# A change to a kernel

A Trainium2 kernel in raw Bass. Each change is traced through the code before it is run; then its result is given, and at the end why.

## The inputs

From the reference program:

~~~python
kernel_name = 'mk_xattn_ffn_d1_seqx_r2_272f84'
~~~

The reference program's inputs, by name, type and shape:

~~~text
x: float32 [2, 1024, 2048]
ctx_4096: float32 [2, 2048, 2048]
L0_xattn_x1_scale: float32 [1]
L0_xattn_x1_zp: float32 [1]
L0_xattn_x2_scale: float32 [1]
L0_xattn_x2_zp: float32 [1]
L0_ffn_W_base: float32 [2048, 2048]
L0_ffn_b_base: float32 [2048]
L0_ffn_W_router: float32 [8, 2048]
L0_ffn_lora_A: float32 [8, 16, 2048]
L0_ffn_lora_B: float32 [8, 2048, 16]
~~~

## The kernel

This version passes the check below. Parts that the changes do not touch are left out, as marked.

~~~python
import concourse.bass as bass
from concourse import mybir
from contextlib import ExitStack
FP32 = mybir.dt.float32
FP16 = mybir.dt.float16
I32 = mybir.dt.int32
U8 = mybir.dt.uint8
ALU = mybir.AluOpType
ACT = mybir.ActivationFunctionType
AX = mybir.AxisListType
P = 128
BATCH = 2
TOKENS = 1024
D = 2048
KT = D // P
JT = D // P
CH = 512
NC = TOKENS // CH
W3 = 342
NCH = 3
QW = NCH * W3
PAIR = 2 * P
FOURS = [(0, PAIR, 2), (PAIR, PAIR, 4), (2 * PAIR, PAIR, 6), (3 * PAIR, QW - 3 * PAIR, 8)]
THREES = [(0, W3, 3), (W3, W3, 6), (2 * W3, W3, 8)]
def pieces(n):
    return FOURS if n < 3 else THREES
def last(n):
    return len(pieces(n)) - 1
RING = 4
NQ = 3
TT = TOKENS // P
E, R = 8, 16
AR = E * R + E
AR1 = AR + 1
EPS = 1e-5
ROUND = 1.5 * 2.0 ** 23
SQRT_D = 46.0
SCALING = 2.0
HALF = KT // 2
PAIRS = KT // 2
STEPS = BATCH * JT
GROUPS = [[0, 1, 2]] + [[n] for n in range(3, JT)] + [[JT, JT + 1]] + [[n] for n in range(JT + 2, STEPS)]
ORDER = [(0, 0), (1, 0), (0, 1), (1, 1), (2, 0), (2, 1)] + [(n, c) for c in (2, 3) for n in range(3)]
ORDER += [(n, c) for g in GROUPS[1:] for c in range(NCH) for n in g]
POS = {nc_: i for i, nc_ in enumerate(ORDER)}
ROWS = BATCH * TT
LN_GROUPS = [(0, 1), (1, 1), (2, 1), (3, 2), (5, 2), (7, 1), (8, 2), (10, 2), (12, 2), (14, 2)]
LN_OF = {t0 + m: (g, m) for g, (t0, w) in enumerate(LN_GROUPS) for m in range(w)}
STATS_AT = {3: 11, 6: 12, 7: 13, 9: 14, 11: 15}
SCALE_AT = {4: 7, 8: 8, 12: 9}
STD_AT = {3: 7, 7: 8, 11: 9}
BYTES_AT = {3: 10, 5: 11, 7: 12, 9: 13, 11: 14, 13: 15}
POOL_ROWS = [2, 4, 6, 9]
POOL_AT = {0: 2, 1: 4, 2: 6, 4: 9}
LOAD_AT = {3: 11, 6: 12, 8: 13, 10: 14, 12: 15}
FOLD_AT = {JT: (0,), JT + 2: (1, 2), JT + 3: (3,), JT + 4: (4,), JT + 5: (5,), JT + 6: (6,), JT + 7: (7,)}
ON_ACT = [0, 1] + list(range(4, STEPS, 2))
ON_DVE = [n for n in range(STEPS) if n not in ON_ACT]
EXPONENT = 0x7F800000
UNITS = JT // 2
PRODUCTS = 7
HOLES = 4
W_SLOTS = 10
PLAIN = NC * JT
DIFF_AT = [2, 3, 4, 6, 7, 8, 10, 11]
FIRST_MADE = {12: (0, 1), 13: (2, 3), 14: (4,), 15: (5, 6)}
MADE = [(0, 0, 1), (1, 1, 1), (4, 2, 4), (2, 2, 4), (3, 0, 4), (5, 1, 1), (6, 3, 4)]
SUMS = (2, 3, 4, 5)
MADE_AT = {p: k for k, (p, _, _) in enumerate(MADE)}
QUARTERS = [(0, 0), (1, 1), (0, 1), (1, 0)]
TAKES = 7
QUARTER_AT = [0, 3, 5, 6]
FREED = [0, 1, 2, 3, 5, 6, 7]
def xattn_ffn(nc, x, xT, ctx, s1, z1, s2, z2, w_t, w_n, bias, ar, b_t, outT):
    es = ExitStack()
    with es:
        base = (nc.sbuf_base + 31) // 32 * 32
        at = {"top": base}
        def take(name, nbytes):
            at[name] = at["top"]
            at["top"] += (nbytes + 31) // 32 * 32
            return at[name]
        def place(name, shape, dtype, offset):
            return nc.alloc_sbuf_tensor_at(name, shape, dtype, offset=offset)
        def small(name, shape, dtype=FP32):
            n = 1
            for d in shape[1:]:
                n *= d
            return place(name, shape, dtype, take(name, n * (2 if dtype == FP16 else 4)))
        XB = [take(f"xb{b}", JT * 2 * TOKENS * 2) for b in range(BATCH)]
        Q = take("q", KT * QW * 2)
        C = take("c", 2 * KT * P * 4)
        CR = take("cr", NQ * KT * P * 2)
        CU = take("cu", KT * P)
        ACC = take("acc", TOKENS * 4)
        XT = take("xt", 3 * TOKENS * 4)
        x2p = [place(f"x2p{b}", [P, JT, 2, TOKENS], FP16, XB[b]) for b in range(BATCH)]
        q1T = [place("q1T0", [P, KT, QW], FP16, XB[1]), place("q1T1", [P, KT, QW], FP16, Q)]
        ROW_AT = [XB[0], XB[1] + KT * QW * 2]
        ROW_SLOTS = [7, 2]
        rows = [[place(f"rows{b}_{s}", [P, D], FP32, ROW_AT[b] + s * D * 4) for s in range(ROW_SLOTS[b])] for b in range(BATCH)]
        q1u = [[place(f"q1u{b}_{s}", [P, D], U8, ROW_AT[b] + ROW_SLOTS[b] * D * 4 + s * D) for s in range(2)] for b in range(BATCH)]
# ... lines 103 to 108 stand in the diff
        xt = [place(f"xt{s}", [P, TOKENS], FP32, XT + s * TOKENS * 4) for s in range(3)]
        acc = place("acc", [P, TOKENS], FP32, ACC)
        ar_p = [small(f"ar_p{s}", [P, KT, AR1], FP16) for s in range(2)]
        w_p = [[place(f"w_p{s}_{h}", [P, KT, P], FP16, Q + (2 * s + h) * KT * P * 2) for h in range(2)] for s in range(2)]
        w_f = [place(f"w_f{s}", [P, HALF, P], FP32, Q + 4 * KT * P * 2 + s * HALF * P * 4) for s in range(2)]
        w_r = [place("w_r0", [P, D // 2], FP32, Q + 4 * KT * P * 2 + 2 * HALF * P * 4), place("w_r1", [P, D // 2], FP32, at["ar_p0"])]
        gt = place("gt", [P, TT, E, E], FP32, C)
        eq = place("eq", [P, TT, E, E], FP32, C + CH * 4)
        h_wide = place("h_wide", [P, P], FP32, C + CH * 4)
        cent = place("cent", [P, TT, E, R], FP32, C + 2 * CH * 4)
        natT = place("natT", [3 * TT, BATCH, P], FP32, C + 4 * CH * 4)
        logit = place("logit", [P, TT, E], FP32, C + 4 * CH * 4 + BATCH * P * 4)
        rank = place("rank", [P, TT, E], FP32, C + 4 * CH * 4 + BATCH * P * 4 + TT * E * 4)
        ex = place("ex", [P, TT, E], FP32, C + 4 * CH * 4 + BATCH * P * 4 + 2 * TT * E * 4)
        xd = [place(f"xd{s}", [P, TOKENS], FP32, C + s * TOKENS * 4) for s in range(2)]
        xd_p = [place(f"xd_p{s}", [P, 2, TOKENS], FP16, C + (2 + s) * TOKENS * 4) for s in range(2)]
        w_q = [place(f"w_q{s}", [P, 2, CH], FP32, C + s * 2 * CH * 4) for s in range(4)]
        rstdB = place("rstdB", [P, TOKENS], FP32, CR)
        meanB = place("meanB", [P, TOKENS], FP32, CR + TOKENS * 4)
        shiftB = place("shiftB", [P, TOKENS], FP32, CR + 2 * TOKENS * 4)
        HW_AT = [CU, XT]
        hwT = [[place(f"hwT{b}_{h}", [P, TOKENS], FP16, HW_AT[b] + h * TOKENS * 2) for h in range(2)] for b in range(BATCH)]
        TAIL = CU + 2 * TOKENS * 2
        b_f = [place(f"b_f{s}", [P, P], FP32, TAIL + s * P * 4) for s in range(2)]
        b_p = [[place(f"b_p{s}_{h}", [P, P], FP16, TAIL + 2 * P * 4 + (2 * s + h) * P * 2) for h in range(2)] for s in range(2)]
        U_AT = [Q + 7 * CH * 8, Q + 7 * CH * 8 + CH * 4, XT + 2 * CH * 4, XT + 3 * CH * 4]
        u = [place(f"u{s}", [P, CH], FP32, U_AT[s]) for s in range(4)]
        sq = [place(f"sq{s}", [P, CH], FP32, XT + (4 + s) * CH * 4) for s in range(2)]
        SLOT_AT = [Q + n * CH * 8 for n in (6, 4, 5, 0, 1, 2)]
        w_slot = [place(f"w_slot{s}", [P, 2, 2, CH], FP16, SLOT_AT[s]) for s in range(W_SLOTS - HOLES)]
        p1c = place("p1c", [P, CH], FP32, Q + 3 * CH * 8)
        u2 = place("u2", [P, CH], FP32, Q + 3 * CH * 8 + CH * 4)
        u3 = place("u3", [P, CH], FP32, CU)
        ct = place("ct", [P, CH], FP32, CU + CH * 4)
        ident16 = small("ident16", [P, P], FP16)
        identF = small("identF", [P, P])
        ones16 = small("ones16", [P, P], FP16)
        onesF = small("onesF", [P, 1])
        stats = [small(f"stats{s}", [P, 4, 6]) for s in range(2)]
        mv = [small(f"mv{s}", [P, 2, 2]) for s in range(2)]
        mean1 = small("mean1", [P, BATCH * TT])
        std1 = small("std1", [P, BATCH * TT])
        lnt = [small(f"lnt{s}", [P, 7, 2]) for s in range(2)]
        eps = small("eps", [P, 1])
        par = small("par", [P, 24])
        asum = small("asum", [P, AR])
        nat = small("nat", [P, 2, BATCH * TT])
        nv = small("nv", [P, BATCH, 8, TT])
        bnd = small("bnd", [P, TT])
        red = small("red", [P, 4])
        spread = small("spread", [P, 2 * P])
        colt = small("colt", [P, 2])
        lower = small("lower", [P, E, E])
        tile1 = small("tile1", [P, 2, TT])
        bias_s = small("bias_s", [P, JT])
        wst = small("wst", [P, 2, 2, 4])
        w_max = small("w_max", [P, 2])
        w_exp = small("w_exp", [P, 2, 2])
        wsc = small("wsc", [P, JT, 2, 2])
        wsum = small("wsum", [P, JT])
        lsc = small("lsc", [P, 4])
        lsc2 = small("lsc2", [P, 2, 2])
        usc = small("usc", [P, 2, 5])
        xsT = small("xsT", [P, 1])
        h_max = small("h_max", [P, 2])
        h_exp = small("h_exp", [P, 2])
        hsc = small("hsc", [P, BATCH, 2])
        assert at["top"] <= nc.sbuf_usable_end, (at["top"], nc.sbuf_usable_end)
        def pc(i):
            return par[:, i:i + 1]
        S1, Z1, S2, Z2 = pc(0), pc(1), pc(2), pc(3)
        IS1, IS2, C1, C2, D1, D2 = pc(4), pc(5), pc(6), pc(7), pc(8), pc(9)
        RC1, RC2, LO1, HI1, LO2, HI2 = pc(10), pc(11), pc(12), pc(13), pc(14), pc(15)
        S12, ND1S, ND2S, DDS, YB = pc(16), pc(17), pc(18), pc(19), pc(20)
        T0, T1, T2 = pc(21), pc(22), pc(23)
        xs = small("xs", [P, 2, 2])
        asc = small("asc", [P, 2])
        assert at["top"] <= nc.sbuf_usable_end, (at["top"], nc.sbuf_usable_end)
        pair = [es.enter_context(nc.psum_tensor(f"pair{i}", [P, 2 * CH], FP32)) for i in range(4)]
        bank = [pair[i // 2][:, (i % 2) * CH:(i % 2 + 1) * CH] for i in range(8)]
        scratch = nc.dram_tensor("scratch", [8, P], FP32, kind="Internal").ap()
        x_kept = nc.dram_tensor("x_kept", [JT, P, TOKENS], FP32, kind="Internal").ap()
        xd_kept = nc.dram_tensor("xd_kept", [JT, P, 2, TOKENS], FP16, kind="Internal").ap()
        nat_rows = nc.dram_tensor("nat_rows", [BATCH, 3, TOKENS], FP32, kind="Internal").ap()
        def sem(name):
            return es.enter_context(nc.semaphore(name))
        par_landed = sem("par_landed")
        par_wide = sem("par_wide")
        par_turned = sem("par_turned")
        par_copied = sem("par_copied")
        par_step = sem("par_step")
        half_landed = sem("half_landed")
        const_ready = sem("const_ready")
        ones_set = sem("ones_set")
        rows_landed = [[sem(f"rows_landed{b}_{s}") for s in range(ROW_SLOTS[b])] for b in range(BATCH)]
        ln_stat = sem("ln_stat")
        ln_newton = sem("ln_newton")
        ln_var = sem("ln_var")
        ln_std = sem("ln_std")
        ln_scale = sem("ln_scale")
# ... lines 209 to 214 stand in the diff
        bound_turned = sem("bound_turned")
        xscale_ready = sem("xscale_ready")
        ctx_landed = [sem(f"ctx_landed{s}") for s in range(2)]
        ctx_bytes = sem("ctx_bytes")
        ctx_ready_act = sem("ctx_ready_act")
        ctx_ready_dve = sem("ctx_ready_dve")
        col_ready = sem("col_ready")
        col_added = sem("col_added")
        xt_landed = [sem(f"xt_landed{s}") for s in range(3)]
        x_stored = [sem(f"x_stored{s}") for s in range(3)]
        y_ready = sem("y_ready")
        y_taken = sem("y_taken")
        hi_done = sem("hi_done")
        sq_done = sem("sq_done")
        lo_done = sem("lo_done")
        acc_done = sem("acc_done")
        stat_ready = sem("stat_ready")
        fold_step = sem("fold_step")
        fold_ready = sem("fold_ready")
        ar_landed = sem("ar_landed")
        ar_max = sem("ar_max")
        ar_scaled = sem("ar_scaled")
        ar_hi = sem("ar_hi")
        ar_lo = sem("ar_lo")
        ar_summed = sem("ar_summed")
        asum_ready = sem("asum_ready")
        h_ready = sem("h_ready")
        nat_step = sem("nat_step")
        nat_std = sem("nat_std")
        route_step = sem("route_step")
        route_exp = sem("route_exp")
        hw_ready = sem("hw_ready")
        hw_step = sem("hw_step")
        nat_prev = sem("nat_prev")
        b_step = sem("b_step")
        pool_step = sem("pool_step")
        nat_ready = sem("nat_ready")
        h_step = sem("h_step")
        h_bound = sem("h_bound")
        h_spread = sem("h_spread")
        h_turned = sem("h_turned")
        h_split = sem("h_split")
        g_step = sem("g_step")
        nat_turned = sem("nat_turned")
        nat_copied = sem("nat_copied")
        nat_out = sem("nat_out")
        spread_landed = [sem(f"spread_landed{b}") for b in range(BATCH + 1)]
        wr_landed = [sem(f"wr_landed{s}") for s in range(2)]
        wf_landed = [sem(f"wf_landed{s}") for s in range(2)]
        b_landed = [sem(f"b_landed{s}") for s in range(2)]
        w_copied = sem("w_copied")
        w_summed = sem("w_summed")
        w_step = sem("w_step")
        w_bound = sem("w_bound")
# ... lines 269 to 307 left out
        def turned_bank(T):
            return bank[5 if T < TT and T % 2 else 6]
# ... lines 310 to 328 left out
            if s < HOLES:
                return x2p[1][:, 2 * s:2 * s + 2, part, CH:TOKENS]
            return w_slot[s - HOLES][:, part, :, :]
        first, second = slice(0, CH), slice(CH, TOKENS)
        X_OF = [(x2p[1], 0, first), (x2p[1], HALF, first), (x2p[0], 0, first), (x2p[0], HALF, second),
                (x2p[0], 0, second), (x2p[1], HALF, second), (x2p[0], HALF, first)]
        XD_AT = [2, 3, 4, 6]
        def x_of(p, k, part):
            t, k0, half = X_OF[p]
            return t[:, k0 + k, part, half]
        def out_at(m):
            if m < PLAIN - 4:
                return 0, m // NC, m % NC
            if m < PLAIN:
                return 0, JT - 2 + m % 2, (m - PLAIN + 4) // 2
            i, q = (m - PLAIN) // 4, (m - PLAIN) % 4
            h, c = QUARTERS[q]
            return 1, i + UNITS * h, c
        OUTS = PLAIN + 4 * UNITS
        LAST = [slice(h * CH // 2, (h + 1) * CH // 2) for h in range(2)]
        LAST_BANK = [2, 3]
        def kept(n):
            return len([m for m in range(JT, n + 1) if m % 3 == n % 3])
        def wait_ctx(engine, n):
            if n in ON_ACT:
                engine.wait_ge(ctx_ready_act, ON_ACT.index(n) + 1)
            else:
                engine.wait_ge(ctx_ready_dve, ON_DVE.index(n) + 1)
        def wait_bytes(engine, T):
            if T in POOL_ROWS:
                engine.wait_ge(q1_bytes_pool, POOL_ROWS.index(T) + 1)
            else:
                engine.wait_ge(q1_bytes, T + 1 - len([t for t in POOL_ROWS if t < T]))
        block = es.enter_context(nc.Block())
        @block.sync
        def _(sp):
            def load_rows(T):
                b = T // TT
                s, use = T % ROW_SLOTS[b], (T % TT) // ROW_SLOTS[b]
                if use:
                    wait_bytes(sp, T - ROW_SLOTS[b])
                if T == 0:
                    sp.dma_start(rows[b][s][:, 0:D // 2], x[T, :, 0:D // 2]).then_inc(half_landed, 16)
                    sp.dma_start(rows[b][s][:, D // 2:D], x[T, :, D // 2:D]).then_inc(rows_landed[b][s], 16)
                    return
                sp.dma_start(rows[b][s][:, :], x[T, :, :]).then_inc(rows_landed[b][s], 16)
            def load_ctx(n):
                if n >= 2:
                    sp.wait_ge(ctx_bytes, n - 1)
                sp.dma_start(ctx_f[n % 2][:, :], ctx[n // JT, n % JT, :, :, :].rearrange("p k n -> p (k n)")).then_inc(ctx_landed[n % 2], 16)
            def load_xt(n):
                if n >= 3:
                    sp.wait_ge(sq_done, n - 2)
                    sp.wait_ge(lo_done, n - 2)
                    if n - 3 >= JT:
# ... lines 384 to 389 stand in the diff
            load_ctx(0)
            load_rows(3)
            load_rows(4)
            load_ctx(1)
            load_rows(5)
            load_rows(6)
            load_ctx(2)
            load_rows(7)
            load_xt(0)
            load_xt(1)
            load_ctx(3)
            load_xt(2)
            load_rows(TT)
            load_rows(TT + 1)
# ... lines 404 to 417 stand in the diff
                    if j == 2:
                        sp.wait_ge(h_ready, BATCH * TT)
                    sp.wait_ge(w_summed, 2 * j)
                elif 2 * j + s:
                    sp.wait_ge(w_summed, 2 * j + s)
                sp.dma_start(w_row(j, s)[:, :], w_n[j * P:(j + 1) * P, s * (D // 2):(s + 1) * (D // 2)]).then_inc(wr_landed[s], 16)
            def load_wf(j):
                for s in range(2):
                    if j:
                        sp.wait_ge(w_lo, 2 * j - 1 + s)
                    sp.dma_start(w_f[s][:, :, :], w_t[j, :, s * HALF:(s + 1) * HALF, :]).then_inc(wf_landed[s], 16)
            def load_b(j):
                if j >= 2:
                    sp.wait_ge(b_step, 4 * j - 4)
                sp.dma_start(b_f[j % 2][:, :], b_t[:, j * P:(j + 1) * P]).then_inc(b_landed[j % 2], 16)
            def rows_out(b):
                sp.wait_ge(nat_copied, b + 1)
                sp.dma_start(nat_rows[b].rearrange("m (t p) -> (m t) p", p=P), natT[:, b, :]).then_inc(nat_out, 16)
            def rows_in(b, c):
                sp.wait_ge(nat_out, 16 * (b + 1))
                if b:
                    sp.wait_ge(u_ready, PLAIN - 2 + 2 * c)
                t = slice(c * CH, (c + 1) * CH) if b else slice(0, TOKENS)
                for m, dst in enumerate((rstdB, meanB, shiftB)):
                    sp.dma_start(dst[:, t], nat_rows[b, m:m + 1, t].to_broadcast([P, t.stop - t.start])).then_inc(spread_landed[b + c], 16)
            def load_x(m):
                b, j, c = out_at(m)
                sp.wait_ge(stored[m % 4], 16 * (m // 4))
                sp.dma_start(u[m % 4][:, :], x_kept[j, :, c * CH:(c + 1) * CH]).then_inc(xr_landed[m % 4], 16)
            def store(m):
                b, j, c = out_at(m)
                sp.wait_ge(u_ready, m + 1)
                sp.dma_start(outT[j * P:(j + 1) * P, b * TOKENS + c * CH:b * TOKENS + (c + 1) * CH], u[m % 4][:, :]).then_inc(stored[m % 4], 16)
            def load_xd(k):
                if k:
                    sp.wait_ge(xd_lo, 2 * k)
                else:
                    sp.wait_ge(h_turned, 2 * NC)
                    sp.wait_ge(h_spread, 2)
                    sp.wait_ge(nat_out, 32)
                    sp.wait_ge(hw_ready, 2)
                for s in range(2):
                    sp.dma_start(xd[s][:, :], x_kept[k + UNITS * s, :, :]).then_inc(xd_landed, 16)
            def store_xd(k):
                sp.wait_ge(xd_lo, 2 * k + 2)
                for s in range(2):
                    sp.dma_start(xd_kept[k + UNITS * s, :, :, :], xd_p[s][:, :, :]).then_inc(xd_stored, 16)
            def xd_load(s):
                k0, half, m = ((0, first, PLAIN - 2), (HALF, second, PLAIN), (0, second, PLAIN), (HALF, first, PLAIN - 2))[s]
                sp.wait_ge(xd_stored, 32 * UNITS)
                sp.wait_ge(g_ready, m)
                sp.wait_ge(u_step, 3 * m)
                for h in range(2):
                    sp.dma_start(x2p[0][:, k0:k0 + HALF, h, half],
                                 xd_kept[k0:k0 + HALF, :, h, half].rearrange("j p t -> p j t")).then_inc(xd_back[s], 16)
            def load_wq(i, s):
                if i == 0:
                    sp.wait_ge(xd_stored, 32 * UNITS)
                elif s == 0:
                    sp.wait_ge(s_lo, PRODUCTS * (i - 1) + 5)
                elif s == 1:
                    sp.wait_ge(s_lo, PRODUCTS * (i - 1) + 6)
                elif s == 2:
# ... lines 481 to 537 left out
                if j + 2 < JT:
                    load_wf(j + 2)
                if j + 4 < JT:
                    load_wr(j + 4, 0)
                    load_wr(j + 4, 1)
                store(2 * j)
                if j in DIFF_AT:
                    store_xd(DIFF_AT.index(j))
            for s in (0, 2, 1, 3):
                load_wq(1, s)
            xd_load(1)
            xd_load(2)
            load_x(PLAIN + 1)
            load_x(PLAIN + 2)
            for i in range(UNITS):
                m = PLAIN + 4 * i
                store(m - 1)
                if i == 0:
                    rows_in(1, 1)
                load_x(m + 3)
                store(m)
                if i + 1 < UNITS:
                    load_x(m + 4)
                    load_b2(i + 1)
                if i + 2 < UNITS:
                    load_wq(i + 2, 0)
                store(m + 1)
                if i + 1 < UNITS:
                    load_x(m + 5)
                if i + 2 < UNITS:
                    load_wq(i + 2, 2)
                    load_wq(i + 2, 1)
                    load_wq(i + 2, 3)
                store(m + 2)
                if i + 1 < UNITS:
                    load_x(m + 6)
            b, j, c = out_at(OUTS - 1)
            for h in range(2):
                sp.wait_ge(last_ready[h], 1)
                t0 = b * TOKENS + c * CH
                sp.dma_start(outT[j * P:(j + 1) * P, t0 + LAST[h].start:t0 + LAST[h].stop], u[(OUTS - 1) % 4][:, LAST[h]]).then_inc(stored[(OUTS - 1) % 4], 16)
            for s in range(4):
                sp.wait_ge(stored[s], 16 * (OUTS // 4 + (s == (OUTS - 1) % 4)))
        @block.scalar
        def _(act):
            A = nc.scalar
            for i, src in enumerate((s1, z1, s2, z2)):
                act.dma_start(acc[0:1, 4 * P + i:4 * P + i + 1], src.rearrange("(a b) -> a b", a=1)).then_inc(par_landed, 16)
            act.wait_ge(ones_set, 1)
            A.activation(colt[:, 0:1], onesF[:, :], ACT.Sqrt)
            def ln_std_of(g):
                t0, w = LN_GROUPS[g]
                act.wait_ge(ln_stat, 2 * (t0 + w))
                A.activation(std1[:, t0:t0 + w], mv[g % 2][:, 0:w, 1], ACT.Sqrt, bias=eps[:, :]).then_inc(ln_std, 1)
            def ln_bytes_of(T):
# ... lines 593 to 608 stand in the diff
                if n >= NQ:
                    act.wait_ge(y_ready, POS[n - NQ, last(n - NQ)] + 1)
                A.activation(ctx_q[n % NQ][:, :, :].rearrange("p k n -> p (k n)"), ctx_u[n % 2][:, :], ACT.Identity, bias=LO2).then_inc(ctx_ready_act, 1)
            def col_add_of(n):
                act.wait_ge(col_ready, n + 1)
                act.wait_ge(y_taken, POS[n, last(n)] + 1)
                A.activation(xt[n % 3][:, :], xt[n % 3][:, :], ACT.Identity, bias=colt[:, n % 2:n % 2 + 1]).then_inc(col_added, 1)
            def hi_of(n):
                b, j = n // JT, n % JT
                act.wait_ge(col_added, n + 1)
                if j == 0:
                    act.wait_ge(xscale_ready, b + 1)
                A.activation(x2p[b][:, j, 0, :], xt[n % 3][:, :], ACT.Copy, scale=xs[:, b, 0:1]).then_inc(hi_done, 1)
                if b:
                    act.dma_start(x_kept[j, :, :], xt[n % 3][:, :]).then_inc(x_stored[n % 3], 16)
            def sq_of(n):
                if n >= 1:
                    act.wait_ge(acc_done, n)
                A.activation(pair[2][:, :], xt[n % 3][:, :], ACT.Square).then_inc(sq_done, 1)
            ln_std_of(0)
            ln_bytes_of(0)
            act.wait_ge(par_step, 4)
            ln_std_of(1)
            ln_copy(0)
            ln_bytes_of(1)
            ln_std_of(2)
            ln_copy(1)
            ctx_act_of(0)
            ln_std_of(3)
            ln_copy(2)
            ln_bytes_of(3)
            ctx_act_of(1)
            ln_copy(3)
            ln_std_of(4)
            ln_copy(4)
            ln_bytes_of(5)
            ln_std_of(5)
            ln_copy(5)
            ln_copy(6)
            ln_bytes_of(7)
            ln_copy(7)
            ln_std_of(6)
            ln_bytes_of(TT)
            for n in range(STEPS):
                col_add_of(n)
                if n == JT + 13:
                    act.wait_ge(ar_lo, 1)
                hi_of(n)
                if n in STD_AT:
                    ln_std_of(STD_AT[n])
                sq_of(n)
                if n == 0:
                    ctx_act_of(4)
                if n == 1:
                    ln_copy(TT)
# ... lines 664 to 667 left out
                if n in BYTES_AT:
                    ln_bytes_of(BYTES_AT[n])
                if n - 1 in BYTES_AT:
                    ln_copy(BYTES_AT[n - 1])
# ... lines 672 to 710 left out
            def s_high(i, k):
# ... lines 712 to 720 left out
                elif g == HOLES:
                    act.wait_ge(w_summed, 2 * JT)
                elif g >= HOLES:
# ... lines 724 to 781 left out
        def _(dve):
# ... lines 783 to 945 left out
            V.tensor_scalar(DDS, T2, S12, float(D), ALU.mult, ALU.mult).then_inc(par_step, 1)
            dve.wait_ge(par_step, 7)
            V.tensor_scalar(T0, T0, S12, float(D), ALU.mult, ALU.mult).then_inc(par_step, 1)
# ... lines 949 to 979 left out
            def fold_of(t):
                c = slice(t * P, (t + 1) * P)
                if t == 0:
                    dve.wait_ge(q1T_copied, ROWS)
# ... lines 984 to 1090 left out
            def natural(b):
# ... lines 1092 to 1094 left out
                for q, n in enumerate(H_BANKS[b]):
                    t0, t1 = 3 * q, min(3 * q + 3, TT)
                    V.tensor_scalar(nv[:, b, MEAN, t0:t1],
                                    bank[n][:, 0:(t1 - t0) * AR1].rearrange("p (t r) -> p t r", r=AR1)[:, :, AR],
                                    xs[:, b, 1:2], 1.0 / D, ALU.mult, ALU.mult)
                V.tensor_scalar(nv[:, b, VE, :], nat[:, 1, g], 1.0 / D, EPS, ALU.mult, ALU.add).then_inc(nat_step, 1)
# ... lines 1101 to 1275 left out
            def quarter_sum(i, k):
# ... lines 1277 to 1286 left out
                elif at == 1:
                    ins = V.tensor_tensor(w_q[2][:, :, :], w_q[2][:, :, :], w_q[0][:, :, :], ALU.subtract)
                elif at == 2:
# ... lines 1290 to 1376 left out
                    w_low(j + 1)
                if j in DIFF_AT:
                    xd_of(DIFF_AT.index(j))
                plain_out(2 * j)
                if j in DIFF_AT:
                    xd_low(DIFF_AT.index(j))
                if j == min(FIRST_MADE):
                    unit_scale(0)
                for k in FIRST_MADE.get(j, ()):
                    make(0, k)
            b2_of(0)
            for i in range(UNITS):
                more = i + 1 < UNITS
                if more:
                    unit_scale(i + 1)
                if i:
                    quarter_out(i - 1, 3)
                else:
                    plain_out(PLAIN - 1)
                if not more:
                    last_unit()
                    break
                make(i + 1, 0)
                make(i + 1, 1)
                quarter_out(i, 0)
                make(i + 1, 2)
                take(i, 1)
                make(i + 1, 3)
                make(i + 1, 4)
                take(i, 2)
                make(i + 1, 5)
                quarter_out(i, 1)
                make(i + 1, 6)
                quarter_out(i, 2)
                b2_of(i + 1)
        @block.gpsimd
        def _(pool):
            G = nc.gpsimd
            G.memset(identF[:, :], 1.0).then_inc(pool_step, 1)
            pool.wait_ge(pool_step, 1)
            G.affine_select(out=identF[:, :], in_=identF[:, :], pattern=[[-1, P]], compare_op=ALU.is_equal, fill=0.0,
                            base=0, channel_multiplier=1).then_inc(const_ready, 1)
            G.memset(lower[:, :, :], 1.0).then_inc(pool_step, 1)
            pool.wait_ge(pool_step, 2)
            G.affine_select(out=lower[:, :, :], in_=lower[:, :, :], pattern=[[1, E], [-1, E]], compare_op=ALU.is_gt, fill=0.0,
                            base=0, channel_multiplier=0).then_inc(const_ready, 1)
            def ctx_bytes_of(n):
                pool.wait_ge(ctx_landed[n % 2], 16 * (n // 2 + 1))
                if n >= 2:
                    wait_ctx(pool, n - 2)
                for q in range(4):
                    c = slice(q * CH, (q + 1) * CH)
                    ins = G.tensor_scalar(ctx_u[n % 2][:, c], ctx_f[n % 2][:, c], IS2, Z2, ALU.mult, ALU.add)
                ins.then_inc(ctx_bytes, 1)
            def row_bytes_of(T):
# ... lines 1432 to 1438 stand in the diff
                for q in range(4):
                    c = slice(2 * q, 2 * q + 2)
                    ins = G.tensor_scalar(byte[:, c, :, :], row[:, c, :, :], lnt[g % 2][:, 4, m:m + 1], lnt[g % 2][:, 5, m:m + 1], ALU.mult, ALU.add)
                ins.then_inc(q1_bytes_pool, 1)
            pool.wait_ge(par_step, 1)
            for n in range(STEPS):
                ctx_bytes_of(n)
                if n in POOL_AT:
                    row_bytes_of(POOL_AT[n])
            def roundtrip(src, done, value, row, out_sem, in_sem, count):
                a = src.shape[1]
                pool.wait_ge(done, value)
                pool.dma_start(scratch[row:row + a, :].rearrange("r p -> (r p)").rearrange("(p a) -> p a", a=a), src).then_inc(out_sem, 16)
                pool.wait_ge(out_sem, count)
                pool.dma_start(spread[:, 0:a * P], scratch[row:row + a, :].rearrange("r p -> (r p)").rearrange("(o q) -> o q", o=1).to_broadcast([P, a * P])).then_inc(in_sem, 16)
            pool.wait_ge(asum_ready, 1)
            for j in range(JT):
                roundtrip(w_max[:, :], w_bound, j + 1, 4, w_out, w_in, 16 * (j + 1))
        @block.tensor
        def _(pe):
            M = nc.tensor
            pe.wait_ge(const_ready, 1)
            pe.wait_ge(par_wide, 1)
            for i in range(4):
                ins = M.transpose(bank[0][:, i:i + 1], acc[0:1, i * P:(i + 1) * P], identF[0:1, 0:1])
            ins.then_inc(par_turned, 1)
            pe.wait_ge(par_step, 4)
# ... lines 1466 to 1474 stand in the diff
                    ins = M.transpose(dst[:, m * P:(m + 1) * P], q1w[b][T % 2][:, m * P:(m + 1) * P], ident16[:, :])
                ins.then_inc(q1_turned, 1)
            def row_sum(T):
                b, t = T // TT, T % TT
                pe.wait_ge(q1T_copied, T + 1)
                for k in range(KT):
                    ins = M.matmul(bank[7][:, T:T + 1], q1T[b][:, k, t * P:(t + 1) * P], ones16[:, 0:1], start=(k == 0), stop=(k == KT - 1))
                return ins
            def chunk(n, c):
                b, at = n // JT, POS[n, c]
                if c == 0:
                    wait_ctx(pe, n)
                t0, w, need = pieces(n)[c]
                pe.wait_ge(q1T_copied, b * TT + need)
                if at >= RING:
                    pe.wait_ge(y_taken, at - RING + 1)
                for k in range(KT):
                    ins = M.matmul(bank[at % RING][:, 0:w], ctx_q[n % NQ][:, k, :], q1T[b][:, k, t0:t0 + w],
                                   start=(k == 0), stop=(k == KT - 1))
                ins.then_inc(y_ready, 1)
            def stat_sums(b):
                pe.wait_ge(acc_done, (b + 1) * JT)
                for t in range(TT):
                    g = BATCH * TT + b * TT + t
                    ins = M.matmul(bank[7][:, g:g + 1], acc[:, t * P:(t + 1) * P], onesF[:, 0:1], start=True, stop=True)
                ins.then_inc(stat_ready, 1)
            def lora_sums():
                pe.wait_ge(ar_summed, 1)
                M.matmul(bank[7][:, 64:64 + AR], spread[:, P:2 * P], asum[:, :], start=True, stop=True).then_inc(asum_ready, 1)
            def folded_sums():
                pe.wait_ge(fold_ready, TT)
                for t in range(TT):
                    for k in range(KT // 4):
                        M.matmul(bank[7][:, TT + t:TT + t + 1], folded[:, k, t * P:(t + 1) * P], ones16[:, 0:1], start=(k == 0), stop=(k == KT // 4 - 1))
            def turn_bound(i):
                pe.wait_ge(bound_wide, i + 1)
                M.transpose(bound_bank(i), spread[:, 0:P], identF[:, :]).then_inc(bound_turned, 1)
            def keep_busy(count):
                for _ in range(count):
                    M.matmul(bank[4][:, 0:P], ones16[:, :], ones16[:, :], start=True, stop=True)
            turn(0)
            turn(1)
            row_sum(0)
            turn(2)
            row_sum(1)
            chunk(0, 0)
            keep_busy(16)
            row_sum(2)
            turn(3)
            turn(4)
            keep_busy(8)
            chunk(1, 0)
            row_sum(3)
            chunk(0, 1)
            chunk(1, 1)
            chunk(2, 0)
            turn(5)
            turn(6)
            row_sum(4)
            chunk(2, 1)
            row_sum(5)
            keep_busy(8)
            chunk(0, 2)
            turn(7)
            chunk(1, 2)
            row_sum(6)
            chunk(2, 2)
            turn_bound(0)
            row_sum(7)
            pe.wait_ge(par_step, 5)
            chunk(0, 3)
            chunk(1, 3)
            chunk(2, 3)
            for n in range(3, STEPS):
                if n == JT:
                    chunk(n, 0)
                    chunk(n + 1, 0)
                    chunk(n, 1)
                    continue
                if n == JT + 1:
                    chunk(n, 1)
                    pe.wait_ge(q1T_copied, ROWS)
                    turn_bound(1)
                    stat_sums(0)
                    chunk(n - 1, 2)
# ... lines 1560 to 1569 stand in the diff
                if n == JT + HALF:
                    folded_sums()
# ... lines 1572 to 1580 stand in the diff
            def turn_h(b):
                pe.wait_ge(hw_ready, b + 1)
                for c in range(NC):
                    for q in range(4):
                        ins = M.transpose(h_turned_bank(b, c)[:, q * P:(q + 1) * P], cent[:, 4 * c + q, :, :].rearrange("p e r -> p (e r)"), identF[:, :])
                    ins.then_inc(h_turned, 1)
            def turn_h_bound(b):
                pe.wait_ge(h_bound, b + 1)
                if b:
                    pe.wait_ge(nat_copied, 2)
                M.transpose(h_bound_bank(b), h_wide[:, :], identF[:, :]).then_inc(h_spread, 1)
            def h_products(b):
                for t in range(TT):
                    if b == 0 and t == 3:
                        stat_sums(1)
                    if b == 1 and t == 4:
                        turn_nat(0)
                    if b == 0 and t == 3:
                        pe.wait_ge(y_taken, len(ORDER))
                        pe.wait_ge(col_ready, STEPS)
                    for q, (xh, ah) in enumerate(((0, 0), (1, 0), (0, 1))):
                        for k in range(KT):
                            ins = M.matmul(h_tile(b, t), x2p[b][:, k, xh, t * P:(t + 1) * P], ar_p[ah][:, k, :],
                                           start=(k == 0 and q == 0), stop=(k == KT - 1 and q == 2))
                    ins.then_inc(h_ready, 1)
            h_products(0)
            pe.wait_ge(lo_done, STEPS)
            h_products(1)
            def lora(m, s, b, t):
                for q, (bh, hh) in enumerate(((0, 0), (0, 1), (1, 0))):
                    ins = M.matmul(lora_bank(m)[:, :], b_p[s][bh][:, :], hwT[b][hh][:, t], start=(q == 0), stop=(q == 2))
                ins.then_inc(g_ready, 1)
            def plain_tile(m):
                b, j, c = out_at(m)
                t = slice(c * CH, (c + 1) * CH)
                if c == 0 and m < PLAIN:
                    pe.wait_ge(w_lo, 2 * j + 2)
                    pe.wait_ge(b_step, 4 * j + 4)
                if m == 1:
                    pe.wait_ge(nat_copied, 1)
                if m == 2:
                    turn_nat(1)
                if m == 3:
                    pe.wait_ge(nat_copied, 2)
                    pe.wait_ge(h_split, 2 * NC + 1)
                if m >= 4:
                    pe.wait_ge(g_taken, m - 3)
                for k in range(KT):
                    if m == 0 and k == 1:
                        turn_h(0)
                        turn_h_bound(0)
                    if m == 2 and k == 9:
                        pe.wait_ge(hw_ready, 2)
                        lora(1, 0, 0, slice(CH, TOKENS))
                        turn_h(1)
# ... lines 1636 to 1645 left out
            def multiply(i, p):
# ... lines 1647 to 1652 left out
                elif g >= 5 and p == 5:
                    pe.wait_ge(p1_copied, i + 1)
                elif g >= 5:
# ... lines 1656 to 1671 left out
            def quarter_lora(i, q):
# ... lines 1673 to 1678 left out
                elif m == PLAIN + 2:
# ... lines 1680 to 1702 left out
def kernel(**inputs):
# ... lines 1704 to 1708 left out
    x = g["x"].reshape(BATCH * TT, P, D)
    W = g["L0_ffn_W_base"]
    arrays = {
        "x": x,
        "xT": g["x"].reshape(-1, D).T,
# ... lines 1714 to 1719 left out
        "ar": np.concatenate([g["L0_ffn_lora_A"].reshape(E * R, D), g["L0_ffn_W_router"]]).reshape(AR, KT, P).transpose(2, 1, 0),
        "b_t": g["L0_ffn_lora_B"].transpose(0, 2, 1).reshape(E * R, D),
# ... lines 1722 to 1728 left out
    args.append(nc.dram_tensor("outT", (D, BATCH * TOKENS), mb.dt.float32, kind="ExternalOutput").ap())
# ... lines 1730 to 1732 left out
    return np.ascontiguousarray(outT.T).reshape(BATCH, TOKENS, D)
~~~

## The check

Each version is built for the chip and then run in the instruction-level simulator with its race detector on. The run must end, and the outputs must be finite and agree with the reference within bounds. A version can fail by a data race, a semaphore race, a deadlock, NaN or inf, wrong values, a read of memory that it has not written, or a refusal by the build. The simulator fills memory that was never written with NaN and refuses most reads of bytes that still belong to an earlier tile. The race detector takes semaphore waits and drains, with what follows from them, as order. Queue order serves between TensorE's matmuls and transposes, except in the row-tile case below; on another engine it does not order a compute instruction's write after an earlier compute instruction's read, whatever the distance. It also counts as data races, when nothing orders them, two engines on one PSUM bank and 32-partition quadrant, reads included; two matmuls from different row tiles of one tiling mode into one bank and quadrant; and two Pool instructions in which different Q7 cores both read or both write the same 16 partitions, the cores being counted from each operand's start partition. A wait on an engine's compute instruction covers its earlier compute instructions. Most reads of SBUF or PSUM bytes last written under another tensor's name are refused, padding included.

## Change 1, to the kernel above

~~~diff
--- before.py
+++ after.py
@@ -103,6 +103,7 @@
         q1w = [[place(f"q1w{b}_{s}", [P, D // 2], FP16, ROW_AT[b] + ROW_SLOTS[b] * D * 4 + s * D) for s in range(2)] for b in range(BATCH)]
         folded = place("folded", [P, HALF, TOKENS], FP16, ROW_AT[1])
         ar_f = place("ar_f", [P, KT, AR], FP32, ROW_AT[1] + 2 * D * 4 + 2 * D)
+        q1t = [place(f"q1t{s}", [P, PAIRS, P], FP16, ROW_AT[1] + 2 * D * 4 + 2 * D + s * D) for s in range(2)]
         ctx_f = [place(f"ctx_f{s}", [P, KT * P], FP32, C + s * KT * P * 4) for s in range(2)]
         ctx_u = [place("ctx_u0", [P, KT * P], U8, CU), place("ctx_u1", [P, KT * P], U8, XB[1] + JT * 2 * TOKENS * 2 - KT * P)]
         ctx_q = [place(f"ctx_q{s}", [P, KT, P], FP16, CR + s * KT * P * 2) for s in range(NQ)]
@@ -209,6 +210,7 @@
         q1_bytes = sem("q1_bytes")
         q1_bytes_pool = sem("q1_bytes_pool")
         q1_turned = sem("q1_turned")
+        q1_moved = [sem(f"q1_moved{s}") for s in range(2)]
         q1T_copied = sem("q1T_copied")
         bound_step = sem("bound_step")
         bound_wide = sem("bound_wide")
@@ -384,6 +386,11 @@
                         sp.wait_ge(x_stored[n % 3], 16 * kept(n - 3))
                 b, j = n // JT, n % JT
                 sp.dma_start(xt[n % 3][:, :], xT[j * P:(j + 1) * P, b * TOKENS:(b + 1) * TOKENS]).then_inc(xt_landed[n % 3], 16)
+            def turn_rows(T):
+                wait_bytes(sp, T)
+                if T - TT >= 2:
+                    sp.wait_ge(q1T_copied, T - 1)
+                sp.dma_start_transpose(q1t[T % 2][:, :, :], q1w[1][T % 2][:, :]).then_inc(q1_moved[T % 2], 16)
             load_rows(0)
             load_rows(1)
             load_rows(2)
@@ -404,14 +411,20 @@
             sp.dma_start(bias_s[:, :], bias).then_inc(par_landed, 16)
             load_ctx(4)
             load_ctx(5)
+            turn_rows(TT)
             load_rows(TT + 2)
             for n in range(3, STEPS):
                 load_xt(n)
                 if n + 3 < STEPS:
                     load_ctx(n + 3)
+                if n == 3:
+                    turn_rows(TT + 1)
+                if n - 3 in BYTES_AT:
+                    turn_rows(BYTES_AT[n - 3])
                 if n in LOAD_AT:
                     load_rows(LOAD_AT[n])
-                if n == JT - 1:
+                if n == JT + 2:
+                    sp.wait_ge(q1T_copied, ROWS)
                     sp.dma_start(ar_f[:, :, :], ar).then_inc(ar_landed, 16)
             def load_wr(j, s):
                 if j >= 2:
@@ -593,16 +606,23 @@
                 b = T // TT
                 g, m = LN_OF[T]
                 act.wait_ge(ln_scale, g + 1)
-                if T % TT >= 2:
+                if b and T - TT >= 2:
+                    act.wait_ge(q1_moved[T % 2], 16 * ((T - TT) // 2))
+                elif T % TT >= 2:
                     act.wait_ge(q1_turned, T - 1)
                 A.activation(q1u[b][T % 2][:, :].rearrange("p (m k e) -> p m e k", e=2, k=P),
                              rows[b][T % ROW_SLOTS[b]][:, :].rearrange("p (m e k) -> p m e k", e=2, k=P), ACT.Identity,
                              bias=lnt[g % 2][:, 5, m:m + 1], scale=lnt[g % 2][:, 4, m:m + 1]).then_inc(q1_bytes, 1)
             def ln_copy(T):
                 b, t = T // TT, T % TT
-                act.wait_ge(q1_turned, T + 1)
+                if b:
+                    act.wait_ge(q1_moved[T % 2], 16 * (t // 2 + 1))
+                    turned = q1t[T % 2][:, :, :].rearrange("p m t -> p (m t)")
+                else:
+                    act.wait_ge(q1_turned, T + 1)
+                    turned = turned_bank(T)
                 A.activation(q1T[b][:, :, t * P:(t + 1) * P].rearrange("p (m e) t -> p m e t", e=2),
-                             turned_bank(T).bitcast(U8).rearrange("p (m t e) -> p m e t", m=PAIRS, e=2),
+                             turned.bitcast(U8).rearrange("p (m t e) -> p m e t", m=PAIRS, e=2),
                              ACT.Identity, bias=LO1).then_inc(q1T_copied, 1)
             def ctx_act_of(n):
                 act.wait_ge(ctx_bytes, n + 1)
@@ -1432,7 +1452,7 @@
                 b = T // TT
                 g, m = LN_OF[T]
                 pool.wait_ge(ln_scale, g + 1)
-                if T % TT >= 2:
+                if b == 0 and T >= 2:
                     pool.wait_ge(q1_turned, T - 1)
                 byte = q1u[b][T % 2][:, :].rearrange("p (m k e) -> p m e k", e=2, k=P)
                 row = rows[b][T % ROW_SLOTS[b]][:, :].rearrange("p (m e k) -> p m e k", e=2, k=P)
@@ -1466,9 +1486,7 @@
             def turn(T):
                 b = T // TT
                 wait_bytes(pe, T)
-                if T >= TT:
-                    pe.wait_ge(q1T_copied, T)
-                elif T >= 2:
+                if T >= 2:
                     pe.wait_ge(q1T_copied, T - 1)
                 dst = turned_bank(T).bitcast(FP16)
                 for m in range(PAIRS):
@@ -1560,10 +1578,6 @@
                     chunk(n, 2)
                     continue
                 chunk(n, 0)
-                if n == 3:
-                    turn(TT)
-                if n == 4:
-                    turn(TT + 1)
                 chunk(n, 1)
                 if n == JT + 10:
                     turn_bound(2)
@@ -1572,9 +1586,6 @@
                 if n == JT + 12:
                     lora_sums()
                 chunk(n, 2)
-                if n - 2 in BYTES_AT:
-                    T = BYTES_AT[n - 2]
-                    turn(T)
             def turn_nat(b):
                 pe.wait_ge(nat_ready, b + 1)
                 M.transpose(nat_bank(b)[0:3 * TT, 0:P], nv[:, b, RSX:SH + 1, :].rearrange("p m t -> p (m t)"), identF[:, :]).then_inc(nat_turned, 1)
~~~

### Trace

**Step 1, hunks in order.**
- Line 103: new `q1t[0..1]`, fp16 [P, 8, 128], 2048 bytes each, starting where `ar_f` starts.
- Line 210: new semaphores `q1_moved[0..1]`.
- SP helper `turn_rows(T)`: waits bytes and `q1T_copied`, then a DMA transpose `q1w[1]` to `q1t`.
- SP main: `turn_rows` at T=8, 9 and from `BYTES_AT`. The `ar_f` load moves from n=15 to n=18 behind `q1T_copied` ≥ 16.
- ACT `ln_bytes_of` and `ln_copy`: for batch 1, `q1_moved` replaces `q1_turned`, and `q1t` replaces the PSUM bank.
- Pool `row_bytes_of`: the `q1_turned` wait stays only for b == 0.
- PE `turn`: the T>=TT branch goes. The calls for T=8, 9 and 10..15 go.

**Step 2, bytes.** `ROW_AT[1]` = XB[1] + 16·1026·2 = +32832. The two row slots take 16384 (to 49216) and `q1u[1]` takes 4096 (to 53312). `q1t` takes 53312 to 57408. `ar_f` takes 53312 to 62016, and `ctx_u1` begins at 63488. So `q1t` overlaps only `ar_f` and, later, `x2p[1]` at j=13 and 14. No SBUF is added. 32832 = 32·1026, so the starts are 32-byte aligned.

**Step 3, legality of the transpose.** The Trainium skill's DMA page requires HWDGE, an SBUF destination, a 2-byte dtype, a partition dim that is a multiple of 16, and 32-byte alignment. Here SP issues it, the destination is SBUF, the dtype is FP16, 128 partitions are used, and Step 2 gives the alignment. The same page warns of two transposing streams; all printed transposes come from SP, one stream. The builder's treatment of a [128, 8, 128] output for a [128, 1024] input is not printed. It has the natural blocked shape, and the fp16 element count agrees.

**Step 4, values.** The old PE loop put the transpose of `q1w[:, m*P:(m+1)*P]` in columns m·P on. The new output holds out[k, m, t] in the same order. `turned` flattens to [P, 1024] fp16, and `bitcast(U8)` gives 2048 bytes, split as (m t e) with m=8, t=128, e=2. That equals the old view of a 2 KiB bank. The copy lands at q1T[k, 2m+e, t], as before. For b=0 the view is still `turned_bank(T)`.

**Step 5, can `q1u[1]` be rewritten while the DMA still reads it?** ACT bytes of T=10 wait `q1_moved[0]` ≥ 16·(2//2) = 16, the completion of transpose 8. T=11 waits `q1_moved[1]` ≥ 16, from transpose 9. T=12 waits 32 and T=15 waits 48, the third completion on slot 1. Pool's only batch-1 row is T=9, the first use of slot 1, so it needs no wait. These are full DMA increments.

**Step 6, can `q1t` be rewritten before ACT has read it?** `turn_rows(10)` waits `q1T_copied` ≥ 9, and the ninth increment is `ln_copy(8)`, the reader of slot 0. T=11 waits 10, which covers `ln_copy(9)`. T=15 waits 14, covering copy 13. ACT increments in row order, so the counts identify the readers. `ln_copy` waits 16·(t//2+1): T=8 gives 16, T=10 gives 32, T=15 gives 64 on slot 1 (t=7, 16·4), and slot 1 carries transposes 9, 11, 13 and 15. That is reached.

**Step 7, could two transposes share one semaphore in flight?** Transpose 10 waits `wait_bytes(10)`: `q1_bytes` ≥ 11−4 = 7. That ACT write itself waited for transpose 8. The same chain holds for 12, 14 and for 9, 11, 13, 15. At most one is in flight per semaphore, so no wait can be met by a mixture.

**Step 8, deadlock at the first trips.** `turn_rows(8)` needs `q1_bytes` ≥ 9−3 = 6: ACT rows 0, 1, 3, 5, 7, 8, all before ACT's loop. The next SP line, `load_rows(10)`, already needed `wait_bytes(8)`. ACT's `ln_copy(8)` at n=1 waits only on this transpose, which precedes `load_xt(3)`. `turn_rows(9)` at SP n=3 needs Pool row 9, done at Pool n=4 after `ctx_bytes_of(4)`, which waits context 2. `load_rows(11)` behind it already needed row 9's bytes. The line that issues `ln_copy(9)` is left out; placed at n=1 or later it finds sq_done ≥ 1 for `load_xt(3)`.

**Step 9, a middle trip.** ACT n=3 makes bytes 10; ACT n=4 runs `ln_copy(10)`, waiting for SP n=6. Does SP n=6 need ACT beyond that point? `load_xt(6)` needs sq_done and lo_done ≥ 4, items 0..3; `sq_of(3)` is at ACT n=3. `load_ctx(9)` needs `ctx_bytes` ≥ 8, so Pool n=7, which waits context 5, an `ON_DVE` item. Context 5 needs the products of item 2. DVE's lines are left out, but its iterations up to 4 face an ACT that has already finished `sq_of(4)`, before its blocking copy. No printed line closes a cycle.

**Step 10, the last trip.** ACT n=13 makes bytes 15; ACT n=14 waits SP n=16. `load_xt(16)` needs 14 finished items, 0..13, and `sq_of(13)` is past. `load_ctx(19)` needs Pool n=17, hence context 15 on DVE, which follows item 12. Context 16 belongs to ACT and its issue line is left out; by the pattern of `ctx_act_of(4)` at n=0 it is earlier. Nothing printed loops.

**Step 11, `ar_f` over `q1t`.** The load waits `q1T_copied` ≥ ROWS = 16. Copies 14 and 15 each waited for their transpose and read `q1t` before incrementing, so both DMA writes and reads precede the load. Is it late? SP n=18 needs sq_done and lo_done ≥ 16 and ACT n=14, while `lora_sums` sits at PE n=28 and `hi_of(29)` waits `ar_lo`. DVE's `ar_landed` wait is left out; only a position before about item 16 would stall it, and the fold work fills items 16 to 23.

**Step 12, `x2p[1]` and banks.** `hi_of(28)` and `hi_of(29)` overwrite `q1u` and `q1t` bytes; ACT has itself waited every `q1_moved`, and `ar_lo` guards j=13. Bank 6 loses its batch-1 turns. PE's removed `q1T_copied` ≥ 8 wait went with `turn(8)`; later `turn_bound(1)` is preceded by `pe.wait_ge(q1T_copied, ROWS)`. `chunk` keeps its own `q1T_copied` wait for batch 1. Remaining turns have T<8, and their wait T−1 is unchanged. `q1_turned` stops at 8; no printed wait asks for more than 8.

**Step 13, weighing.** No fault is found in the printed lines. The riskiest access is the `ar_f` load over `q1t`, closed by `sp.wait_ge(q1T_copied, ROWS)`. Rewriting `q1t` is closed by `sp.wait_ge(q1T_copied, T - 1)`. What remains is the unseen DVE position of the `ar` work and the builder's acceptance of the 3-D transpose. The forecast is a pass.

Verdict before the run: it passes the check (chance of passing: 77 in 100).

### Result

The version read memory that it had not written, or went out of bounds.

~~~text
RuntimeError: Attempt to read data for sbuf tensor q1w1_0_68 (id: 25) accessed memory that's potentially conflicting with
  - q1u1_0_64 (line 84, 
~~~

## Trying a fix

The message, cut after "line 84,", refuses a read under the name q1w1_0 of bytes that conflict with q1u1_0. Line 84 counts to the allocation call in `place`. `q1w[1][0]` and `q1u[1][0]` share one start and 2048 bytes. Row 8's bytes are written by ACT through `q1u[b][T % 2]`; `turn_rows(TT)` then reads them through `q1w[1][T % 2]`, a name nothing ever writes. The semaphores are in order; the name is wrong. The line at fault is `sp.dma_start_transpose`. PE's reads through `q1w` passed before, so likely the refusal falls on the DMA's read. A repair must read the writer's tensor as FP16. Doing it at the transpose serves both slots and both writers, ACT and Pool. `q1t` is already written and read under its own name.

~~~diff
--- before.py
+++ after.py
@@ -391,5 +391,5 @@
                 if T - TT >= 2:
                     sp.wait_ge(q1T_copied, T - 1)
-                sp.dma_start_transpose(q1t[T % 2][:, :, :], q1w[1][T % 2][:, :]).then_inc(q1_moved[T % 2], 16)
+                sp.dma_start_transpose(q1t[T % 2][:, :, :], q1u[1][T % 2][:, :].bitcast(FP16)).then_inc(q1_moved[T % 2], 16)
             load_rows(0)
             load_rows(1)
~~~

The source becomes the tensor that ACT and Pool wrote, and `bitcast(FP16)` turns [128, 2048] bytes into the same [128, 1024] elements. Addresses, counts and space stay as they were. The new risk is a transpose that refuses the reinterpreted source. Faults hidden so far may also show: the block order of the 3-D output, or the left-out DVE wait on `ar_landed`. A pass is more likely than not. Chance of passing: 73 in 100.

The patched version produced NaN or inf.

~~~text
NonfiniteError: q1u1_0_64 has 6509 nan elements, 4.965972900390625%
~~~

### A second try, on top of the first

The first fault is gone: the source is now read under its writer's name, and another fault that it hid shows. The message counts 6509 NaN elements in q1u1_0, 4.966 percent. 6509 over 131072 gives that share, and 131072 is [128, 1024], so the count is of the FP16 reading in `turn_rows`. No byte need be missing: each FP16 element is two quantized bytes, and a byte of 124 to 127 or 252 to 255 in the high place sets every exponent bit, which with a nonzero fraction is a NaN. The DMA transpose set this off by moving raw byte pairs as floats. A repair that keeps the DMA transpose must move them as 2-byte integers on both sides, since unequal dtypes would make a cast. `q1t` becomes uint16, and `ln_copy` still views it as bytes.

~~~diff
--- before.py
+++ after.py
@@ -104,5 +104,5 @@
         folded = place("folded", [P, HALF, TOKENS], FP16, ROW_AT[1])
         ar_f = place("ar_f", [P, KT, AR], FP32, ROW_AT[1] + 2 * D * 4 + 2 * D)
-        q1t = [place(f"q1t{s}", [P, PAIRS, P], FP16, ROW_AT[1] + 2 * D * 4 + 2 * D + s * D) for s in range(2)]
+        q1t = [place(f"q1t{s}", [P, PAIRS, P], mybir.dt.uint16, ROW_AT[1] + 2 * D * 4 + 2 * D + s * D) for s in range(2)]
         ctx_f = [place(f"ctx_f{s}", [P, KT * P], FP32, C + s * KT * P * 4) for s in range(2)]
         ctx_u = [place("ctx_u0", [P, KT * P], U8, CU), place("ctx_u1", [P, KT * P], U8, XB[1] + JT * 2 * TOKENS * 2 - KT * P)]
@@ -391,5 +391,5 @@
                 if T - TT >= 2:
                     sp.wait_ge(q1T_copied, T - 1)
-                sp.dma_start_transpose(q1t[T % 2][:, :, :], q1u[1][T % 2][:, :].bitcast(FP16)).then_inc(q1_moved[T % 2], 16)
+                sp.dma_start_transpose(q1t[T % 2][:, :, :], q1u[1][T % 2][:, :].bitcast(mybir.dt.uint16)).then_inc(q1_moved[T % 2], 16)
             load_rows(0)
             load_rows(1)
~~~

A uint16 element has no NaN pattern, both sides keep one 2-byte dtype, and sizes, addresses and semaphores are unchanged. The main risk is the dtype rule: the Trainium skill's DMA page names bf16 and fp16 for the transpose, so the build may refuse an integer type although its size fits. The block order of the 3-D output and the left-out DVE lines are also still untested. A pass is somewhat more likely than a failure. Chance of passing: 66 in 100.

The patched version passed the check.

The pass confirms that the simulator accepts a uint16 source and the 3-D output's block order; it was not run on a chip, and the page's dtype list names bf16 and fp16. The patch only quiets the check: bytes, addresses and waits are unchanged. The change is kept whole. The first try's "A repair must read the writer's tensor as FP16" was false: the writer's name was needed, but the FP16 reading made the NaN. "a name nothing ever writes" holds for the printed lines. PE's `turn` still reads `q1w[0]` as FP16, which passes.

## Why change 1 failed

The check refuses most reads of bytes last written under another tensor's name, and can fail on NaN. The second run shows that it judges the DMA source by the dtype of the read: byte pairs taken as FP16 can be NaN, as uint16 they cannot.

Before the change these rows went through TensorE's read of `q1w`, which passed. `wait_bytes(sp, T)` orders the write, so on a chip the failing version would read the intended bytes (not run).

The trace in hindsight. Step 4 fell short, though the layouts it compared are right: it treated `q1w` as holding the row bytes, without asking under which name they were written. Step 5 asked "can `q1u[1]` be rewritten while the DMA still reads it?", taking the two names for one buffer. The printed lines showed the difference: both byte producers write `q1u[b][T % 2]`, and `place(f"q1w{b}_{s}", ...)` is a separate tensor.

Step 3 accepted FP16 as a legal 2-byte dtype without asking what values raw byte pairs make in it; it missed the second fault, which the first try's run showed. The patched version needed the integer type as well as the name.

The printed lines do not settle why a TensorE read of `q1w` is let through while the DMA read is refused.

Step 13's "No fault is found in the printed lines" was false, and its pass forecast falls with it; neither message reports the `ar_f` load that it called riskiest.

To carry over. When a read moves to a new engine or a DMA, check that the tensor name it reads is the name its bytes were last written under, and that its dtype gives raw bytes no NaN pattern; an alias that another engine's read got by with may be refused for the new reader; an integer bitcast of the written tensor is what passed here.
